# Reordering of the last groups' output transposes on the tensor engine and of the output-bias and second-normalisation work on GpSimd

A Trainium2 kernel in raw Bass, reviewed for correctness before it was run.

## The reference

~~~python
import numpy as np
import jax
import jax.numpy as jnp
def _softmax(x, axis=-1):
    return jax.nn.softmax(x, axis=axis)
def _gelu(x):
    return jax.nn.gelu(x, approximate=True)
def _silu(x):
    return jax.nn.silu(x)
def _sigmoid(x):
    return jax.nn.sigmoid(x)
def _layernorm(x, axis=-1, eps=1e-05):
    m = jnp.mean(x, axis=axis, keepdims=True)
    v = jnp.var(x, axis=axis, keepdims=True)
    return (x - m) / jnp.sqrt(v + eps)
def _scatter_add(tgt, idx, src, axis=0):
    return tgt.at[idx].add(src)
def _segment_sum(src, seg, n):
    return jax.ops.segment_sum(src, seg, n)
kernel_name = 'mk_audio_tower_d1_tok_audfeat512_r4_70044e'
def setup_inputs(seed: int=0):
    np.random.seed(seed)
    _w = jnp.asarray
    def _rec_inputs():
        import jax
        import jax.numpy as jnp
        _rk = jax.random.key(seed)
        x = 7.22013e-05 + 1.00017 * jax.random.normal(jax.random.fold_in(_rk, 1), (32, 750, 8), jnp.float32)
        return x
    x = _rec_inputs()
    def _L0_tok_setup():
        import jax, jax.numpy as jnp
        import numpy as np
        PATCH_LENGTH = 16
        STRIDE = 8
        D_MODEL = 128
        N_FEATURES = 8
        key = jax.random.key(seed)
        kx, kw, kb = jax.random.split(key, 3)
        x = jax.random.normal(kx, (64, 1024, N_FEATURES), dtype=jnp.float32)
        in_dim = PATCH_LENGTH * N_FEATURES
        bound = 1.0 / np.sqrt(in_dim)
        W = jax.random.uniform(kw, (in_dim, D_MODEL), dtype=jnp.float32, minval=-bound, maxval=bound)
        b = jax.random.uniform(kb, (D_MODEL,), dtype=jnp.float32, minval=-bound, maxval=bound)
        return {'x': x, 'W': W, 'b': b}
    _L0_tok_all = _L0_tok_setup()
    _L0_tok_in = {k: v for k, v in _L0_tok_all.items() if k in ('W', 'b')}
    del _L0_tok_all
    def _L0_attn_setup():
        import jax, jax.numpy as jnp
        import numpy as np
        S_DIM = 128
        E_DIM = 256
        SQRT_S = 128.0 ** 0.5
        EPS = 1e-05
        def _rope(x):
            S = x.shape[1]
            half = x.shape[-1] // 2
            pos = jnp.arange(S, dtype=jnp.float32)
            inv_freq = 10000.0 ** (jnp.arange(half, dtype=jnp.float32) / half)
            sinus = pos[:, None, None] * inv_freq[None, None, :]
            sin, cos = (jnp.sin(sinus), jnp.cos(sinus))
            x1, x2 = (x[..., :half], x[..., half:])
            return jnp.concatenate([x1 * cos - x2 * sin, x2 * cos + x1 * sin], axis=-1)
        key = jax.random.key(seed)
        ks = jax.random.split(key, 8)
        B, S, H = (64, 128, 128)
        uv_dim = 2 * E_DIM + S_DIM
        lim = (6.0 / (H + uv_dim)) ** 0.5
        return {'x': jax.random.normal(ks[0], (B, S, H), dtype=jnp.float32), 'ln_g': jnp.ones((1,), dtype=jnp.float32), 'uv_w': jax.random.uniform(ks[1], (uv_dim, H), minval=-lim, maxval=lim, dtype=jnp.float32), 'uv_b': jnp.zeros((uv_dim,), dtype=jnp.float32), 'gamma': jax.random.uniform(ks[2], (2, S_DIM), dtype=jnp.float32), 'beta': jax.random.uniform(ks[3], (2, S_DIM), dtype=jnp.float32), 'w_bias': jax.random.uniform(ks[4], (2 * S - 1,), dtype=jnp.float32), 'o_w': jax.random.normal(ks[5], (H, E_DIM), dtype=jnp.float32) * 0.02, 'o_b': jnp.zeros((H,), dtype=jnp.float32)}
    _L0_attn_all = _L0_attn_setup()
    _L0_attn_in = {k: v for k, v in _L0_attn_all.items() if k in ('ln_g', 'uv_w', 'uv_b', 'gamma', 'beta', 'w_bias', 'o_w', 'o_b')}
    del _L0_attn_all
    def _L0_ffn_setup():
        import jax, jax.numpy as jnp
        import numpy as np
        FP8_MAX = 448.0
        K, N = (128, 128)
        key = jax.random.key(seed)
        kx, kw = jax.random.split(key)
        x = jax.random.normal(kx, (8, 2048, K), dtype=jnp.float32)
        weight = jax.random.normal(kw, (K, N), dtype=jnp.float32) * 0.02
        return {'x': x, 'weight': weight}
    _L0_ffn_all = _L0_ffn_setup()
    _L0_ffn_in = {k: v for k, v in _L0_ffn_all.items() if k in ('weight',)}
    del _L0_ffn_all
    return {'x': x, 'L0_tok_W': _L0_tok_in['W'], 'L0_tok_b': _L0_tok_in['b'], 'L0_attn_ln_g': _L0_attn_in['ln_g'], 'L0_attn_uv_w': _L0_attn_in['uv_w'], 'L0_attn_uv_b': _L0_attn_in['uv_b'], 'L0_attn_gamma': _L0_attn_in['gamma'], 'L0_attn_beta': _L0_attn_in['beta'], 'L0_attn_w_bias': _L0_attn_in['w_bias'], 'L0_attn_o_w': _L0_attn_in['o_w'], 'L0_attn_o_b': _L0_attn_in['o_b'], 'L0_ffn_weight': _L0_ffn_in['weight']}
def reference(x, L0_tok_W, L0_tok_b, L0_attn_ln_g, L0_attn_uv_w, L0_attn_uv_b, L0_attn_gamma, L0_attn_beta, L0_attn_w_bias, L0_attn_o_w, L0_attn_o_b, L0_ffn_weight):
    import jax
    import jax.numpy as jnp
    def _L0_tok_ref(x, W, b):
        import jax, jax.numpy as jnp
        import numpy as np
        PATCH_LENGTH = 16
        STRIDE = 8
        D_MODEL = 128
        N_FEATURES = 8
        B, L, C = x.shape
        n_patches = (L - PATCH_LENGTH) // STRIDE + 1
        starts = jnp.arange(n_patches) * STRIDE
        idx = starts[:, None] + jnp.arange(PATCH_LENGTH)[None, :]
        patches = x[:, idx, :]
        patches = patches.reshape(B, n_patches, PATCH_LENGTH * C)
        out = jnp.einsum('bnk,kd->bnd', patches, W) + b
        return out
    def _L0_attn_ref(x, ln_g, uv_w, uv_b, gamma, beta, w_bias, o_w, o_b):
        import jax, jax.numpy as jnp
        import numpy as np
        S_DIM = 128
        E_DIM = 256
        SQRT_S = 128.0 ** 0.5
        EPS = 1e-05
        def _rope(x):
            S = x.shape[1]
            half = x.shape[-1] // 2
            pos = jnp.arange(S, dtype=jnp.float32)
            inv_freq = 10000.0 ** (jnp.arange(half, dtype=jnp.float32) / half)
            sinus = pos[:, None, None] * inv_freq[None, None, :]
            sin, cos = (jnp.sin(sinus), jnp.cos(sinus))
            x1, x2 = (x[..., :half], x[..., half:])
            return jnp.concatenate([x1 * cos - x2 * sin, x2 * cos + x1 * sin], axis=-1)
        B, S, H = x.shape
        norm = jnp.linalg.norm(x, axis=-1, keepdims=True) * H ** (-0.5)
        xn = x / jnp.maximum(norm, EPS) * ln_g
        act = jax.nn.silu(xn @ uv_w.T + uv_b)
        u = act[..., :E_DIM]
        v = act[..., E_DIM:2 * E_DIM]
        base = act[..., 2 * E_DIM:]
        base = base[:, :, None, :] * gamma + beta
        base = _rope(base)
        q, k = (base[:, :, 0, :], base[:, :, 1, :])
        qk = jnp.einsum('bsd,btd->bst', q, k)
        idx = jnp.arange(S)[None, :] - jnp.arange(S)[:, None] + (S - 1)
        qk = qk + w_bias[idx]
        kernel = jnp.square(jax.nn.relu(qk / SQRT_S))
        out = u * jnp.einsum('bst,bte->bse', kernel, v)
        out = out @ o_w.T + o_b
        return out + x
    def _L0_ffn_ref(x, weight):
        import jax, jax.numpy as jnp
        import numpy as np
        FP8_MAX = 448.0
        K, N = (128, 128)
        B, S, _ = x.shape
        x2d = x.reshape(-1, K)
        x_amax = jnp.max(jnp.abs(x2d))
        x_scale = FP8_MAX / jnp.maximum(x_amax, 1e-12)
        x_fp8 = jnp.clip(x2d * x_scale, -FP8_MAX, FP8_MAX).astype(jnp.float8_e4m3fn)
        w_amax = jnp.max(jnp.abs(weight))
        w_scale = FP8_MAX / jnp.maximum(w_amax, 1e-12)
        w_fp8 = jnp.clip(weight.T * w_scale, -FP8_MAX, FP8_MAX).astype(jnp.float8_e4m3fn)
        res = jnp.matmul(x_fp8.astype(jnp.float32), w_fp8.astype(jnp.float32).T)
        out = res * (1.0 / x_scale * (1.0 / w_scale))
        return out.reshape(B, S, N).astype(x.dtype)
    h = _L0_tok_ref(x, L0_tok_W, L0_tok_b)
    h = h + _L0_attn_ref(_layernorm(h, axis=-1), L0_attn_ln_g, L0_attn_uv_w, L0_attn_uv_b, L0_attn_gamma, L0_attn_beta, L0_attn_w_bias, L0_attn_o_w, L0_attn_o_b)
    h = h + _L0_ffn_ref(_layernorm(h, axis=-1), L0_ffn_weight)
    return h
_drawn_inputs = setup_inputs
def setup_inputs(seed=0):
    import zlib
    import numpy as np
    out = dict(_drawn_inputs(seed))
    spreads = {'L0_attn_uv_b': (0.0, 0.1), 'L0_attn_o_b': (0.0, 0.1)}
    factors = {'L0_attn_w_bias': 8.0}
    for name, (base, spread) in spreads.items():
        noise = np.random.default_rng([zlib.crc32(name.encode()), seed]).standard_normal(out[name].shape)
        drawn = base * np.exp(spread * noise) if base else spread * noise
        out[name] = jnp.asarray(drawn.astype(out[name].dtype))
    for name, factor in factors.items():
        out[name] = (out[name] * factor).astype(out[name].dtype)
    return out
~~~

## The kernel before

This version passed the check below.

Parts that the change does not touch are left out, as marked.

~~~python
import numpy as np
import concourse.bass as bass
import concourse.mybir as mybir
from concourse.alu_op_type import AluOpType as ALU
from contextlib import ExitStack
F32 = mybir.dt.float32
F32R = mybir.dt.float32r
BF16 = mybir.dt.bfloat16
I32 = mybir.dt.int32
ACT = mybir.ActivationFunctionType
AX = mybir.AxisListType.X
SEQS, FRAMES, CHANNELS = 32, 750, 8
PATCH, STRIDE = 16, 8
S = (FRAMES - PATCH) // STRIDE + 1
D = 128
E = 256
GB = 4
G = SEQS // GB
T = GB * S
TILE = (0, 128, T - 128)
NT = len(TILE)
REPEAT = 2 * 128 - TILE[2]
EPS = 1e-5
FP8_MAX = 448.0
EXPONENT_BITS = 0x7F800000
LEAST_EXPONENT = 2.0 ** -6
ROUNDER = 1.5 * 2.0 ** 20
ROUND_LEAST = ROUNDER * LEAST_EXPONENT
BY_ACT = 2
(C_BU0, C_BU1, C_BBASE, C_GQ, C_GK, C_BQ, C_BK, C_GQS, C_GKS, C_BQS, C_BKS, C_LNG, C_BBASES) = range(13)
NCOL = 13
R_B, R_OB, R_VB, NROW = 0, D, 2 * D, 2 * D + E
FILL = (5, 6, 6)
FOLD = 32
K_ID, K_COS, K_SIN, NCONST = 0, D, D + S, D + 2 * S
def build(nc, patches, tok_w, uv_t, o_t, ffn_w, cols, rows, bias_t, consts, out):
    ctx = ExitStack()
    with ctx:
        def sb(name, shape, dt=F32):
            return ctx.enter_context(nc.sbuf_tensor(name, shape, dt))
        def sem(name):
            return ctx.enter_context(nc.semaphore(name))
# ... lines 43 to 62 left out
        least = sb("least", [128, 1])
        ident = con[:, K_ID:K_ID + 128]
        xT = [sb(f"xT{p}", [D, T]) for p in (0, 1)]
        xn = [sb(f"xn{p}", [128, NT, D]) for p in (0, 1)]
# ... lines 67 to 77 left out
        prod = [sb(f"prod{p}", [128, 2, T]) for p in (0, 1)]
        yn = [sb(f"yn{p}", [128, NT, D]) for p in (0, 1)]
        ssum = sb("ssum", [S, T])
        hcur = [sb(f"hcur{p}", [128, NT * D]) for p in (0, 1)]
# ... lines 82 to 104 left out
        bank = [ctx.enter_context(nc.psum_tensor(f"bank{i}", [128, 512], F32)) for i in range(8)]
        h_ps, tr_ps, ring, kv_ps, so_ps = (bank[0], bank[4]), bank[1], bank[2:4], bank[5:7], bank[7]
        ffn_ps = [ring, kv_ps]
        x_in = [sem(f"x_in{p}") for p in (0, 1)]
# ... lines 109 to 119 left out
        wmax_part, wmax_all, xmax_part, xmax_all = (sem(n) for n in ("wmax_part", "wmax_all", "xmax_part", "xmax_all"))
        h_ready, xt_ready, ring_ready, qk_ready, kv_ready, o_ready, yt_ready, ffn_ready = (
            sem(n) for n in ("h_ready", "xt_ready", "ring_ready", "qk_ready", "kv_ready", "o_ready", "yt_ready", "ffn_ready"))
        res_ready, xn_ready, xnT_ready, silu_done, yT_ready, xs_ready, z_ready = (
            sem(n) for n in ("res_ready", "xn_ready", "xnT_ready", "silu_done", "yT_ready", "xs_ready",
                             "z_ready"))
        cos_ready, p_ready, pow1_ready, pow2_ready, kern_ready, yn_ready, out_ready = (
            sem(n) for n in ("cos_ready", "p_ready", "pow1_ready", "pow2_ready", "kern_ready", "yn_ready", "out_ready"))
        (raw1, mean1, guard1, powin1_ready, gain_ready, scale_ready, raw2, mean2, powin2_ready, offset2_ready,
         prod_ready, half_ready, rope_ready, h2_ready, h2_kept, sum_ready, low_ready, q_exp, q_magic, q_sum, yq_ready, scales_ready,
         out_scale_ready) = (
            sem(n) for n in ("raw1", "mean1", "guard1", "powin1_ready", "gain_ready", "scale_ready", "raw2", "mean2",
                             "powin2_ready", "offset2_ready", "prod_ready", "half_ready", "rope_ready", "h2_ready",
                             "h2_kept", "sum_ready", "low_ready", "q_exp", "q_magic", "q_sum", "yq_ready",
                             "scales_ready", "out_scale_ready"))
        amax_ready, last_ready = sem("amax_ready"), sem("last_ready")
        out_done = sem("out_done")
        block = ctx.enter_context(nc.Block())
        class Group:
# ... lines 139 to 145 left out
            def there(self):
                return not isinstance(self.n, int) or 0 <= self.n < G
            def first(self):
                return isinstance(self.n, int) and self.n == 0
            def late(self):
                return isinstance(self.n, int) and self.n >= G - 3
            def last(self):
                return isinstance(self.n, int) and self.n == G - 1
        def wait(eng, s, value):
            if not isinstance(value, int) or value > 0:
                eng.wait_ge(s, value)
        def wait_apart(eng, s, value, passed, count):
            if not isinstance(value, int):
                eng.wait_ge(passed, count)
            wait(eng, s, value)
        FIRST, LOOP_FROM, LOOP_TO = -3, 1, 5
# ... lines 162 to 169 left out
        def scores_bank(g):
            return h_ps[(g.n + 1) % 2] if g.late() else so_ps
        def store_tiles(eng, n):
            rows_of = h2[:, bass.ts(n, NT * D)].rearrange("p (j d) -> p j d", j=NT)
            eng.dma_start(out[n * T:n * T + 256, :].rearrange("(j p) d -> p j d", p=128),
                          rows_of[:, 0:2, :]).then_inc(out_done, 16)
        def store_ends(eng, q):
            rows_of = h2[:, bass.ts(q, 2 * NT * D)].rearrange("p (g j d) -> p g j d", g=2, j=NT)
            to = out[bass.ts(q, 2 * T), :].rearrange("(g t) d -> g t d", g=2)
            eng.dma_start(to[:, 256:T, :].rearrange("g t d -> t g d"), rows_of[REPEAT:128, :, 2, :]).then_inc(out_done, 16)
        def per_batch(ap, b):
            return ap[:, b * S:(b + 1) * S]
        def by_seq(ap):
            return ap.rearrange("p (b s) -> p b s", b=GB)
        def every_seq(ap, n=128):
            return ap.unsqueeze(1).to_broadcast([n, GB, S])
        @block.sync
        def _(sp):
            def load_x(g):
                sp.dma_start(xT[g.par][:, :], patches[:, bass.ts(g.n, T)]).then_inc(x_in[g.par], 16)
            load_x(Group(0, 0))
            sp.dma_start(rowf[:, :], rows).then_inc(row_in, 16)
            sp.dma_start(wuv[:, :], uv_t).then_inc(uv_in, 16)
            sp.dma_start(con[:, :], consts).then_inc(con_in, 16)
            load_x(Group(0, 1))
            sp.dma_start(col[:, :], cols).then_inc(col_in, 16)
            sp.dma_start(biasT[:, :], bias_t).then_inc(bias_in, 16)
            sp.dma_start(wo[:, :, :], o_t.rearrange("(c p) d -> p c d", p=128)).then_inc(wo_in, 16)
            sp.dma_start(obias[:, :], rows[R_OB * FOLD // NROW:(R_OB + D) * FOLD // NROW, :].rearrange("a b -> (a b)")
                         .unsqueeze(0).to_broadcast([128, D])).then_inc(obias_in, 16)
            sp.dma_start(wffn[:, :], ffn_w).then_inc(ffnw_in, 16)
            def step(k):
                g = k + 3
                if g.there() and g.c >= 2:
                    wait(sp, h_ready, g.n - 1)
                    load_x(g)
                g = k + 1
                if g.there() and not g.last():
                    wait(sp, silu_done, 5 * g.n + 1)
                    for lo, hi in ((0, 64), (64, 0)):
                        sp.dma_start(bswp[g.par][lo:lo + 64, :], base[g.par][hi:hi + 64, :]).then_inc(swapped[g.par], 16)
            steps(sp, step)
            for n in range(G - 2):
                sp.wait_ge(out_ready, n + 1)
                store_tiles(sp, n)
                if n % 2 == 1:
                    store_ends(sp, n // 2)
            sp.wait_ge(out_done, 3 * 16 * (G // 2))
        @block.tensor
        def _(pe):
            mm = nc.tensor.matmul
            def ring_use(g, j):
                wait(pe, silu_done, 5 * g.n + j - 1)
                return ring[(g.c + j) % 2]
            def split_product(to, w, x, first, last):
                mm(to, w[0], x[0], start=first, stop=False)
                mm(to, w[1], x[0], start=False, stop=False)
                return mm(to, w[0], x[1], start=False, stop=last)
            def project_features(g, j, lo):
                ps = ring_use(g, j)
                w = wuvh[:, lo:lo + 128], wuvl[:, lo:lo + 128]
                split_product(ps[:, 0:T], w, (xnTh[g.par][:, :], xnTl[g.par][:, :]), True, True).then_inc(ring_ready, 1)
            def keep_clock(bank_, times):
                for _ in range(times):
                    mm(bank_[:, :], zeros[:, 0:128], zeros[:, :], start=True, stop=True)
            pe.wait_ge(zeros_ready, 1)
            keep_clock(kv_ps[1], FILL[0])
            def scores(g):
                if g.there():
                    if g.late():
                        pe.wait_ge(res_ready, min(g.n + 2, G))
                    else:
                        wait(pe, h2_ready, g.n)
                    wait(pe, rope_ready, 2 * (g.n + 1))
                    for b in range(GB):
                        last = mm(per_batch(scores_bank(g)[0:S, :], b), per_batch(kT[g.par], b), per_batch(qT[g.par], b),
                                  start=True, stop=True)
                    last.then_inc(qk_ready, 1)
            def step(k):
                g = k + 1
                if g.there():
                    if g.c == 0:
                        pe.wait_ge(wuvl_ready, 1)
                    wait(pe, low_ready, g.n + 1)
                    project_features(g, 0, 2 * E)
                if g.last():
                    pe.wait_ge(wswp_ready, 1)
                    pe.wait_ge(res_ready, g.n)
                    split_product(scores_bank(g)[:, 0:T], (wswp[:, 0, :], wswp[:, 1, :]),
                                  (xnTh[g.par][:, :], xnTl[g.par][:, :]), True, True).then_inc(swp_ready, 1)
                g = k + 3
                if g.there():
                    ps = h_ps[g.par]
                    wait(pe, res_ready, g.n - 1)
                    to = ps[:, 0:NT * D].rearrange("p (j d) -> p j d", j=NT)
                    if g.first():
                        pe.wait_ge(ones_ready, 1)
                        pe.wait_ge(row1_in, 16)
                        mm(to, ones2[0:1, :].bitcast(F32), row1[:, :].unsqueeze(1).to_broadcast([1, NT, D]),
                           start=True, stop=False)
                        pe.wait_ge(tokw_in, 16)
                    wait(pe, x_in[g.par], 16 * (g.pair + 1))
                    for j, t0 in enumerate(TILE):
                        last = mm(ps[:, j * D:(j + 1) * D], xT[g.par][:, t0:t0 + 128], wtok[:, :],
                                  start=(j == 0 and not g.first()), stop=(g.first() and j == NT - 1))
                    if g.first():
                        last.then_inc(h_ready, 1)
                    else:
                        if g.c == 1:
                            pe.wait_ge(rows_ready, 2 * 16)
                        mm(to, ones2[:, :], row2[:, R_B:R_B + D].unsqueeze(1).to_broadcast([2, NT, D]),
                           start=False, stop=True).then_inc(h_ready, 1)
                if not k.last():
                    scores(k)
                g = k + 1
                if g.there():
                    for half in range(2):
                        ps = ring_use(g, 1 + half)
                        mm(ps[0:S, :].rearrange("p (b e) -> p b e", b=2), ones2[:, 0:S],
                           row2[:, R_VB:R_VB + E].unsqueeze(1).to_broadcast([2, 2, E]), start=True, stop=False)
                        for b2 in range(2):
                            b = 2 * half + b2
                            x = per_batch(xnTh[g.par], b), per_batch(xnTl[g.par], b)
                            last = split_product(ps[0:S, b2 * E:(b2 + 1) * E], x, (wuvh[:, E:2 * E], wuvl[:, E:2 * E]),
                                                 False, b2 == 1)
                        last.then_inc(ring_ready, 1)
                g = k + 2
                if g.there():
                    if g.c == 0:
                        keep_clock(kv_ps[1], FILL[1])
                        pe.wait_ge(con_in, 16)
                    wait(pe, xn_ready, g.n + 1)
                    for j, t0 in enumerate(TILE):
                        last = nc.tensor.transpose(tr_ps[:, t0:t0 + 128], xn[g.par][:, j, :], ident)
                    last.then_inc(xt_ready, 1)
                    if g.c == 0:
                        keep_clock(kv_ps[1], FILL[2])
                g = k
                if g.there():
                    wait(pe, silu_done, 5 * g.n + 3)
                    wait(pe, prod_ready, 2 * g.n)
                    wait(pe, kern_ready, g.n + 1)
                    for c in range(2):
                        for b in range(GB):
                            last = mm(per_batch(kv_ps[c], b), vv[g.par][:, b, c * 128:(c + 1) * 128],
                                      per_batch(kern[g.par], b), start=True, stop=True)
                        last.then_inc(kv_ready, 1)
                g = k + 1
                if g.last():
                    scores(g)
                if g.there():
                    for c in range(2):
                        project_features(g, 3 + c, c * 128)
                g = k
                if g.there():
                    if g.c == 0:
                        pe.wait_ge(wo_in, 16)
                    wait(pe, kern_ready, g.n + 1)
                    if g.late():
                        pe.wait_ge(h2_ready, g.n)
                    for c in range(2):
                        wait(pe, prod_ready, 2 * g.n + c + 1)
                        for j, t0 in enumerate(TILE):
                            last = mm(so_ps[:, j * D:(j + 1) * D], prod[g.par][:, c, t0:t0 + 128], wo[:, c, :],
                                      start=(j == 0 and c == 0), stop=(j == NT - 1 and c == 1))
                    last.then_inc(o_ready, 1)
                g = k + -1
                if g.there():
                    wait(pe, yn_ready, g.n + 1)
                    if (g + 3).there():
                        wait(pe, low_ready, g.n + 4)
                    else:
                        wait(pe, low_ready, G)
                        wait(pe, yT_ready, g.n)
                    for j, t0 in enumerate(TILE):
                        last = nc.tensor.transpose(tr_ps[:, t0:t0 + 128], yn[g.par][:, j, :], ident)
                    last.then_inc(yt_ready, 1)
            steps(pe, step)
            pe.wait_ge(wq_ready, 1)
            for q in range(G // 2):
                wait(pe, z_ready, 2 * (q - 1))
                pe.wait_ge(yq_ready, q + 1)
                for g in range(2):
                    if g == 1 and q == G // 2 - 1:
                        pe.wait_ge(yq_ready, q + 2)
                    for j, t0 in enumerate(TILE):
                        last = mm(ffn_ps[q % 2][g][:, j * D:(j + 1) * D], yq[q % 2][:, g * T + t0:g * T + t0 + 128],
                                  wq[:, :], start=True, stop=True)
                    last.then_inc(ffn_ready, 1)
        @block.scalar
        def _(act):
            run = nc.scalar.activation
            act.dma_start(row1[:, :], rows[0:D * FOLD // NROW, :].rearrange("a b -> (a b)").unsqueeze(0)).then_inc(row1_in, 16)
            act.dma_start(wtok[:, :], tok_w).then_inc(tokw_in, 16)
            act.wait_ge(warm_ready, 1)
            run(warm[:, 1:2], warm[:, 0:1], ACT.Silu)
            act.wait_ge(uv_in, 16)
            run(wuvh[:, :], wuv[:, :], ACT.Copy).then_inc(wuvh_ready, 1)
            def silu(g, j, to, src, **kw):
                wait(act, ring_ready, 5 * g.n + j + 1)
                run(to, src, ACT.Silu, **kw).then_inc(silu_done, 1)
            def swap_weights():
                for part, w in enumerate((wuvh, wuvl)):
                    for lo, hi in ((0, D // 2), (D // 2, 0)):
                        last = run(wswp[:, part, lo:lo + D // 2], w[:, 2 * E + hi:2 * E + hi + D // 2], ACT.Copy)
                last.then_inc(wswp_ready, 1)
            def transposed_output(g):
                if g.there():
                    wait(act, yt_ready, g.n + 1)
                    run(yT[:, bass.ts(g.n, T)], tr_ps[:, 0:T], ACT.Copy).then_inc(yT_ready, 1)
            def step(k):
                g = k + 1
                if g.there():
                    if g.c == 0:
                        act.wait_ge(col_in, 16)
                    wait(act, p_ready, g.n - 1)
                    silu(g, 0, base[g.par][:, :], ring[g.c % 2][:, 0:T], bias=col[:, C_BBASE:C_BBASE + 1])
                if g.last():
                    act.wait_ge(swp_ready, 1)
                    run(bswp[g.par][:, :], scores_bank(g)[:, 0:T], ACT.Silu,
                        bias=col[:, C_BBASES:C_BBASES + 1]).then_inc(swp_silu, 1)
                    transposed_output(k + -2)
                g = k + 2
                if g.there():
                    wait(act, scale_ready, g.n + 1)
                    wait(act, xt_ready, g.n - 1)
                    for j in range(NT):
                        last = run(xn[g.par][:, j, :], h_ps[g.par][:, j * D:(j + 1) * D], ACT.Identity,
                                   scale=rxg[:, j:j + 1], bias=nmrx[:, j:j + 1])
                    last.then_inc(xn_ready, 1)
                g = k + -1
                if g.there() and (g + 2).there():
                    wait(act, h2_ready, g.n + 1)
                    run(h2[:, bass.ts(g.n, NT * D)], hcur[g.par][:, :], ACT.Copy).then_inc(h2_kept, 1)
                g = k + 1
                if g.there():
                    wait(act, kv_ready, 2 * (g.n - 1))
                    for half in range(2):
                        silu(g, 1 + half, vv[g.par][:, 2 * half:2 * half + 2, :],
                             ring[(g.c + 1 + half) % 2][0:S, :].rearrange("p (b e) -> p b e", b=2))
                if isinstance(k.n, int) and k.n == LOOP_TO:
                    swap_weights()
                g = k + 2
                if g.there():
                    wait(act, xt_ready, g.n + 1)
                    run(xnTh[g.par][:, :], tr_ps[:, 0:T], ACT.Copy).then_inc(xnT_ready, 1)
                g = k + 1
                if g.there():
                    wait(act, prod_ready, 2 * (g.n - 1))
                    for c in range(2):
                        silu(g, 3 + c, uT[g.par][:, c, :], ring[(g.c + 3 + c) % 2][:, 0:T],
                             bias=col[:, C_BU0 + c:C_BU0 + c + 1])
                g = k + 2
                if g.there():
                    wait(act, resid_ready, g.n + 1)
                    for j in range(NT):
                        last = run(h2[:, bass.ds(g.n * (NT * D) + j * D, D)], h_ps[g.par][:, j * D:(j + 1) * D],
                                   ACT.Identity, scale=ra1[g.par][:, j:j + 1], bias=nmra[g.par][:, j:j + 1])
                    last.then_inc(res_ready, 1)
                if not (k + 2).last():
                    transposed_output(k + -1)
            steps(act, step)
            act.wait_ge(yT_ready, G)
            act.wait_ge(scales_ready, 1)
            def scale_in(q):
                y = yT[:, T:2 * T] if q == 0 else yT[:, bass.ts(q, 2 * T)]
                run(y, y, ACT.Copy, scale=xmag[:, 2:3]).then_inc(xs_ready, 1)
            def scale_out(q):
                for g in range(2):
                    n = 2 * q + g
                    act.wait_ge(ffn_ready, n + 1)
                    wait(act, out_ready, n - 1)
                    run(zz[g][:, :], ffn_ps[q % 2][g][:, 0:NT * D], ACT.Copy, scale=xmag[:, 4:5]).then_inc(z_ready, 1)
            def rounder(q):
                act.wait_ge(q_exp, q + 1)
                run(magic[q % 2][:, :], expn[q % 2][:, :].bitcast(F32), ACT.Relu, scale=ROUNDER,
                    bias=least[:, :]).then_inc(rest_ready, 1)
            for q in range(G // 2):
                scale_in(q)
            act.wait_ge(out_scale_ready, 1)
            act.wait_ge(yq_ready, 1)
            rounder(2)
            scale_out(0)
            act.wait_ge(yq_ready, 2)
            rounder(3)
            scale_out(1)
            scale_out(2)
            for n in (G - 2, G - 1):
                act.wait_ge(last_ready, n - (G - 2) + 1)
                store_tiles(act, n)
            store_ends(act, G // 2 - 1)
        @block.gpsimd
        def _(pool):
            nc.gpsimd.memset(warm[:, :], 0.0).then_inc(warm_ready, 1)
            nc.gpsimd.memset(expo[:, :], -0.5).then_inc(expo_ready, 1)
            pool.wait_ge(parts_ready, 1)
            for i in range(2):
                pool.dma_start(row2[i:i + 1, :], rowp[:, i, :]).then_inc(rows_ready, 16)
            pool.wait_ge(expo_ready, 1)
            pool.wait_ge(wuvh_ready, 1)
            nc.gpsimd.tensor_tensor(wuvl[:, :], wuv[:, :], wuvh[:, :].bitcast(F32), ALU.subtract).then_inc(wuvl_ready, 1)
            pool.wait_ge(con_in, 16)
            def cosines(g):
                if g.there():
                    wait(pool, silu_done, 5 * g.n + 1)
                    wait(pool, rope_ready, 2 * (g.n - 1))
                    nc.gpsimd.tensor_tensor(by_seq(pcos[g.par][:, :]), by_seq(base[g.par][:, :]),
                                            every_seq(con[:, K_COS:K_COS + S]), ALU.mult).then_inc(cos_ready, 1)
            def sines(g):
                if g.there():
                    if g.last():
                        pool.wait_ge(swp_silu, 1)
                    else:
                        wait(pool, swapped[g.par], 32 * (g.pair + 1))
                    nc.gpsimd.tensor_tensor(by_seq(psin[g.par][:, :]), by_seq(bswp[g.par][:, :]),
                                            every_seq(con[:, K_SIN:K_SIN + S]), ALU.mult).then_inc(p_ready, 1)
            def output_bias(g):
                if g.there():
                    if g.c == 0:
                        pool.wait_ge(obias_in, 16)
                    wait(pool, res_ready, g.n + 1)
                    h = h2[:, bass.ts(g.n, NT * D)].rearrange("p (j d) -> p j d", j=NT)
                    nc.gpsimd.tensor_tensor(h, h, obias[:, :].unsqueeze(1).to_broadcast([128, NT, D]),
                                            ALU.add).then_inc(biased_ready, 1)
            def second_powers(g):
                if g.there():
                    wait(pool, powin2_ready, g.n + 1)
                    if g.last():
                        pool.wait_ge(yn_ready, G - 1)
                    nc.gpsimd.tensor_tensor(rr2[:, :], powin2[:, :], expo[:, 0:NT], ALU.pow).then_inc(pow2_ready, 1)
            def second_output(g):
                if g.there():
                    wait_apart(pool, offset2_ready, g.n + 1, con_in, 16)
                    for j in range(NT):
                        last = nc.gpsimd.tensor_scalar(yn[g.par][:, j, :], hcur[g.par][:, j * D:(j + 1) * D],
                                                       rr2[:, j:j + 1], nmr2[:, j:j + 1], ALU.mult, ALU.add)
                    last.then_inc(yn_ready, 1)
            def first_powers(g):
                if g.there():
                    wait(pool, powin1_ready, g.n + 1)
                    if g.first():
                        nc.gpsimd.tensor_tensor(rr1[:, NT:], powin1[:, NT:], expo[:, NT:], ALU.pow).then_inc(pow0_ready, 1)
                        nc.gpsimd.tensor_tensor(rr1[:, 0:NT], powin1[:, 0:NT], expo[:, 0:NT], ALU.pow).then_inc(pow1_ready, 1)
                    else:
                        nc.gpsimd.tensor_tensor(rr1[:, :], powin1[:, :], expo[:, :], ALU.pow).then_inc(pow1_ready, 1)
            def step(k):
                cosines(k + 1)
                if (k + 1).last():
                    sines(k + 1)
                    output_bias(k)
                    second_powers(k + -1)
                else:
                    output_bias(k)
                    second_powers(k + -1)
                    sines(k + 1)
                if k.there():
                    second_output(k + -1)
                first_powers(k + 3)
                if k.first():
                    pool.wait_ge(wmax_part, 1)
                    nc.gpsimd.partition_all_reduce(wmag[:, 1:2], wmag[:, 0:1], 128,
                                                   bass.bass_isa.ReduceOp.max).then_inc(wmax_all, 1)
            steps(pool, step)
            pool.wait_ge(xmax_part, 1)
            nc.gpsimd.partition_all_reduce(xmag[:, 1:2], xmag[:, 0:1], 128, bass.bass_isa.ReduceOp.max).then_inc(xmax_all, 1)
            pool.wait_ge(q_magic, 2)
            nc.gpsimd.tensor_tensor(summed[1][:, :], yT[:, bass.ts(1, 2 * T)], magic[1][:, :], ALU.add).then_inc(sum1_ready, 1)
            pool.wait_ge(h2_kept, G - 2)
            for n in range(G - 2):
                pool.wait_ge(z_ready, n + 1)
                h = h2[:, bass.ts(n, NT * D)]
                nc.gpsimd.tensor_tensor(h, zz[n % 2][:, :], h, ALU.add).then_inc(out_ready, 1)
        @block.vector
        def _(dve):
            v = nc.vector
            done = [0]
            def link(ins):
                done[0] += 1
                ins.then_inc(setup, 1)
                dve.wait_ge(setup, done[0])
            v.memset(zeros[:, :], 0.0).then_inc(zeros_ready, 1)
            v.memset(ones2[:, :].bitcast(F32), 1.0).then_inc(ones_ready, 1)
            dve.wait_ge(row_in, 16)
            link(v.tensor_copy(rowp[:, 0, :], rowf[:, :]))
            v.tensor_tensor(rowp[:, 1, :], rowf[:, :], rowp[:, 0, :].bitcast(F32), ALU.subtract).then_inc(parts_ready, 1)
            v.memset(amax[:, G:G + 1], 1e-12)
            v.memset(least[:, :], -ROUND_LEAST)
            def ropes_of_beta():
                dve.wait_ge(col_in, 16)
                for t, b, bs in ((tq, C_BQ, C_BQS), (tk, C_BK, C_BKS)):
                    link(v.tensor_scalar(t[:, :], con[:, K_COS:K_COS + S], col[:, b:b + 1], None, ALU.mult))
                    link(v.scalar_tensor_tensor(t[:, :], con[:, K_SIN:K_SIN + S], col[:, bs:bs + 1], t[:, :],
                                                ALU.mult, ALU.add))
            def weight_maximum():
                dve.wait_ge(ffnw_in, 16)
                v.tensor_reduce(wmag[:, 0:1], wffn[:, :], AX, ALU.max, apply_absolute_value=True).then_inc(wmax_part, 1)
            def weight_scale():
                dve.wait_ge(wmax_all, 1)
                link(v.tensor_scalar(wmag[:, 5:6], wmag[:, 1:2], 1e-12, None, ALU.max))
                link(v.reciprocal(wmag[:, 6:7], wmag[:, 5:6]))
                link(v.tensor_scalar(wmag[:, 2:3], wmag[:, 6:7], FP8_MAX, None, ALU.mult))
                v.reciprocal(wmag[:, 3:4], wmag[:, 2:3])
            def scale_weight():
                link(v.tensor_scalar(wrnd[:, 0, :], wffn[:, :], wmag[:, 2:3], FP8_MAX, ALU.mult, ALU.min))
                v.tensor_scalar(wexp[:, :], wrnd[:, 0, :].bitcast(I32), EXPONENT_BITS, None,
                                ALU.bitwise_and).then_inc(wexp_ready, 1)
            def quantise_weight():
                dve.wait_ge(wexp_ready, 1)
                link(v.tensor_scalar(wrnd[:, 1, :], wexp[:, :].bitcast(F32), LEAST_EXPONENT, ROUNDER, ALU.max, ALU.mult))
                link(v.tensor_tensor(wrnd[:, 2, :], wrnd[:, 0, :], wrnd[:, 1, :], ALU.add))
                v.tensor_tensor(wq[:, :], wrnd[:, 2, :], wrnd[:, 1, :], ALU.subtract).then_inc(wq_ready, 1)
            def residual_gain(g):
                v.tensor_scalar(ra1[g.par][:, :], rr1[:, 0:NT], 1.0, None, ALU.add)
                v.scalar_tensor_tensor(nmra[g.par][:, :], mv1[:, :, 0], -1.0, rr1[:, 0:NT], ALU.mult, ALU.mult).then_inc(resid_ready, 1)
            def gate(g, c):
                if g.there():
                    wait(dve, silu_done, 5 * g.n + 5)
                    wait(dve, kv_ready, 2 * g.n + c + 1)
                    v.scalar_tensor_tensor(prod[g.par][:, c, :], kv_ps[c][:, 0:T], 1.0 / D, uT[g.par][:, c, :],
                                           ALU.mult, ALU.mult).then_inc(prod_ready, 1)
            def rotate(g, c):
                if g.there():
                    wait(dve, cos_ready, g.n + 1)
                    to, t, gg = ((qT, tq, C_GQ), (kT, tk, C_GK))[c]
                    v.scalar_tensor_tensor(by_seq(to[g.par][:, :]), by_seq(pcos[g.par][:, :]), col[:, gg:gg + 1],
                                           every_seq(t[:, :]), ALU.mult, ALU.add).then_inc(half_ready, 1)
            def rotate_rest(g):
                if g.there():
                    wait(dve, p_ready, g.n + 1)
                    for c, (to, gs) in enumerate(((qT, C_GQS), (kT, C_GKS))):
                        wait(dve, half_ready, 2 * g.n + c + 1)
                        v.scalar_tensor_tensor(to[g.par][:, :], psin[g.par][:, :], col[:, gs:gs + 1],
# ... lines 602 to 624 left out
            def second_offset(g):
                if g.there():
                    wait(dve, pow2_ready, g.n + 1)
                    v.scalar_tensor_tensor(nmr2[:, :], mv2[:, :, 0], -1.0, rr2[:, :],
                                           ALU.mult, ALU.mult).then_inc(offset2_ready, 1)
                    if not (g + 1).there():
                        wait(dve, offset2_ready, g.n + 1)
                        for j in range(NT):
                            last = v.tensor_scalar(yn[g.par][:, j, :], hcur[g.par][:, j * D:(j + 1) * D],
                                                   rr2[:, j:j + 1], nmr2[:, j:j + 1], ALU.mult, ALU.add)
                        last.then_inc(yn_ready, 1)
            def largest(g):
                if g.there():
                    wait(dve, yn_ready, g.n + 1)
                    v.tensor_reduce(amax[:, bass.ds(g.n, 1)], yn[g.par][:, :, :].rearrange("p j d -> p (j d)"), AX,
                                    ALU.max, apply_absolute_value=True).then_inc(amax_ready, 1)
            def scores_with_bias(g):
# ... lines 642 to 652 left out
            def gains(g):
                if g.there():
                    if g.c == 0:
                        dve.wait_ge(col_in, 16)
                        dve.wait_ge(pow0_ready, 1)
                    else:
                        wait(dve, pow1_ready, g.n + 1)
                    v.tensor_scalar(rxg[:, :], rr1[:, NT:], col[:, C_LNG:C_LNG + 1], None, ALU.mult).then_inc(gain_ready, 1)
# ... lines 661 to 687 left out
            def low_bits(g):
                if g.there():
                    wait(dve, xnT_ready, g.n + 1)
                    v.tensor_tensor(xnTl[g.par][:, :], tr_ps[:, 0:T], xnTh[g.par][:, :].bitcast(F32),
                                    ALU.subtract).then_inc(low_ready, 1)
            def step(k):
                join(k + -1)
# ... lines 695 to 769 left out
            def sums(q):
                if q < BY_ACT:
                    dve.wait_ge(q_magic, q + 1)
                    lacks = 0.0
                else:
                    dve.wait_ge(rest_ready, q - BY_ACT + 1)
                    lacks = ROUND_LEAST
                v.scalar_tensor_tensor(summed[q % 2][:, :], magic[q % 2][:, :], lacks, yT[:, bass.ts(q, 2 * T)],
                                       ALU.add, ALU.add).then_inc(q_sum, 1)
            def differences(q, lo, hi):
                lacks = 0.0 if q < BY_ACT else ROUND_LEAST
                v.scalar_tensor_tensor(yq[q % 2][:, lo:hi], summed[q % 2][:, lo:hi], lacks, magic[q % 2][:, lo:hi],
                                       ALU.subtract, ALU.subtract).then_inc(yq_ready, 1)
# ... lines 783 to 817 left out
def kernel(x, L0_tok_W, L0_tok_b, L0_attn_ln_g, L0_attn_uv_w, L0_attn_uv_b, L0_attn_gamma, L0_attn_beta,
# ... lines 819 to 845 left out
    args = [nc.dram_tensor(k, t.shape, F32, kind="ExternalInput").ap() for k, t in arrays.items()]
    out = nc.dram_tensor("out", (SEQS * S, D), F32, kind="ExternalOutput").ap()
# ... lines 848 to 851 left out
~~~

## The change

The change shortens the pipeline's tail. The tensor engine no longer waits for group 5's normalised output at the end of step 6; it transposes that group in step 7, after the last group's kernel-times-value products, so those products can start sooner. GpSimd adds the output bias of the last group one step earlier, and `second_powers` waits on `yn_ready` for each of the last three groups, so that `rr2` is not overwritten while it is still being read.

~~~diff
--- before.py
+++ after.py
@@ -244,8 +244,19 @@
                     for b in range(GB):
                         last = mm(per_batch(scores_bank(g)[0:S, :], b), per_batch(kT[g.par], b), per_batch(qT[g.par], b),
                                   start=True, stop=True)
                     last.then_inc(qk_ready, 1)
+            def transpose_output(g):
+                if g.there():
+                    wait(pe, yn_ready, g.n + 1)
+                    if (g + 3).there():
+                        wait(pe, low_ready, g.n + 4)
+                    else:
+                        wait(pe, low_ready, G)
+                        wait(pe, yT_ready, g.n)
+                    for j, t0 in enumerate(TILE):
+                        last = nc.tensor.transpose(tr_ps[:, t0:t0 + 128], yn[g.par][:, j, :], ident)
+                    last.then_inc(yt_ready, 1)
             def step(k):
                 g = k + 1
                 if g.there():
                     if g.c == 0:
@@ -313,8 +324,10 @@
                         for b in range(GB):
                             last = mm(per_batch(kv_ps[c], b), vv[g.par][:, b, c * 128:(c + 1) * 128],
                                       per_batch(kern[g.par], b), start=True, stop=True)
                         last.then_inc(kv_ready, 1)
+                if k.last():
+                    transpose_output(k + -2)
                 g = k + 1
                 if g.last():
                     scores(g)
                 if g.there():
@@ -332,19 +345,10 @@
                         for j, t0 in enumerate(TILE):
                             last = mm(so_ps[:, j * D:(j + 1) * D], prod[g.par][:, c, t0:t0 + 128], wo[:, c, :],
                                       start=(j == 0 and c == 0), stop=(j == NT - 1 and c == 1))
                     last.then_inc(o_ready, 1)
-                g = k + -1
-                if g.there():
-                    wait(pe, yn_ready, g.n + 1)
-                    if (g + 3).there():
-                        wait(pe, low_ready, g.n + 4)
-                    else:
-                        wait(pe, low_ready, G)
-                        wait(pe, yT_ready, g.n)
-                    for j, t0 in enumerate(TILE):
-                        last = nc.tensor.transpose(tr_ps[:, t0:t0 + 128], yn[g.par][:, j, :], ident)
-                    last.then_inc(yt_ready, 1)
+                if not (k + 1).last():
+                    transpose_output(k + -1)
             steps(pe, step)
             pe.wait_ge(wq_ready, 1)
             for q in range(G // 2):
                 wait(pe, z_ready, 2 * (q - 1))
@@ -493,10 +497,10 @@
                                             ALU.add).then_inc(biased_ready, 1)
             def second_powers(g):
                 if g.there():
                     wait(pool, powin2_ready, g.n + 1)
-                    if g.last():
-                        pool.wait_ge(yn_ready, G - 1)
+                    if g.late():
+                        pool.wait_ge(yn_ready, g.n)
                     nc.gpsimd.tensor_tensor(rr2[:, :], powin2[:, :], expo[:, 0:NT], ALU.pow).then_inc(pow2_ready, 1)
             def second_output(g):
                 if g.there():
                     wait_apart(pool, offset2_ready, g.n + 1, con_in, 16)
@@ -516,11 +520,13 @@
                 cosines(k + 1)
                 if (k + 1).last():
                     sines(k + 1)
                     output_bias(k)
+                    output_bias(k + 1)
                     second_powers(k + -1)
                 else:
-                    output_bias(k)
+                    if not k.last():
+                        output_bias(k)
                     second_powers(k + -1)
                     sines(k + 1)
                 if k.there():
                     second_output(k + -1)
~~~

## The check

The check is the build for the chip, then a run in the instruction-level simulator with its race detector on. The run must end, and the outputs must be finite and agree with the reference within bounds. The ways it can end:

A. it passes
B. a data race: two accesses to the same memory (SBUF, PSUM or DRAM) that nothing orders, a PSUM bank conflict among them
C. a semaphore race: a wait that different increments can meet, or an increment or clear that is not ordered with a wait and can change what the wait sees
D. deadlock or hang: instructions wait on each other for ever, whether the build finds the cycle, the simulator stops, or the run times out
E. NaN or inf turns up in an output or on the way
F. wrong values: finite, but they differ from the reference by more than the check allows
G. a read of memory that was never written or still holds another tile's data, or an access out of bounds
H. the build refuses the kernel: no space, an operand or instruction that the hardware rules do not allow, or a check of the builder such as low-precision accumulation
I. the chip stops the program with an error

## The review, before the run

Sizes: S = 92, T = 368, G = 8. The symbolic loop covers k = 1..4, taking `LOOP_TO` as its exclusive end. There `late()` and `last()` are false, so only the unrolled tail changes.

**Transpose coverage and order.** The tail call `if not (k + 1).last()` gives group 4 at k=5, nothing at k=6, group 6 at k=7 and group 7 at k=8. `if k.last()` gives group 5 at k=7, ahead of group 6. Each group is transposed once and in order, so `yt_ready` still counts groups. ACT consumes group 4 early in k=6, group 5 at the end of k=6, group 6 at k=7 and group 7 at k=8, which is the same order.

**Deadlock, the main suspicion.** ACT now stands at the end of its step 6 on `yt_ready` ≥ 6, until PE is midway through step 7.
- Before that point PE needs `silu_done` ≥ 38, `prod_ready` ≥ 14 and `kern_ready` ≥ 8.
- ACT has issued `silu(7, 3)` and `silu(7, 4)` by then, so `silu_done` reaches 40. ACT's remaining step work is only yT copies.
- PE's transpose of group 5 needs `yn_ready` ≥ 6 from Pool step 6, `low_ready` ≥ 8, and `yT_ready` ≥ 5 from ACT's early copy of group 4. None of these depends on PE step 7. Previously PE asked for the same values even earlier.
- Pool's early `output_bias(7)` waits for `res_ready` ≥ 8, produced at the end of ACT step 5. `sines(7)` comes before it and already waits for `swp_silu` from ACT step 6, so this wait cannot block.
- `second_powers` for 5, 6 and 7 waits for `yn_ready` ≥ 5, 6 and 7. Those are Pool's own `second_output(4)`, `(5)` and `(6)`, earlier in its stream.

**tr_ps (bank 1).** Only the transposes write it. Group 5 waits for `yT_ready` ≥ 5, group 6 for ≥ 6 and group 7 for ≥ 7, so ACT has drained the previous contents each time. `low_ready` ≥ 8 covers DVE's last read. No unordered bank access was found.

**yn[1].** PE now reads group 5 later, and DVE writes group 7 into the same buffer. The transpose precedes `o(7)` in PE order. `o_ready` = 8 gates the join of group 7, hence `powin2`, `pow2_ready` and DVE's write. The Trainium skill's TensorE page says matmuls complete in program order, which supports this chain. yn[0] for group 6 follows PE's unchanged transpose of group 4.

**rr2 and nmr2.** `second_output(5)` reads both. `second_powers(6)` overwrites `rr2` only after `pool.wait_ge(yn_ready, g.n)` with value 6. DVE overwrites `nmr2` after `pow2_ready` ≥ 7, which follows that wait.

**hcur[1], the least trusted place.** `biased_ready` = 8 used to follow `second_output(5)` in Pool's stream; now it precedes it. Join 7 therefore loses that ordering against Pool's read of hcur[1]. Another path remains: `yn_ready` 6, then PE's transpose of group 5, then `o(7)`, then `o_ready` 8, then the join. ACT's `h2_kept` copy of group 5 precedes the later group-7 silus, which PE waits for before `kv(7)`. The join's body is not shown, but it must consume `so_ps` and hence wait for `o_ready`.

**h2 slot 7.** ACT writes it, then `res_ready` ≥ 8, then Pool adds in place, then `biased_ready`. `output_bias(7)` runs once: k=6 adds it, and `if not k.last()` suppresses it at k=7.

**Other banks.** `kv_ps` is guarded by `prod_ready` ≥ 14 and `so_ps` by `h2_ready` ≥ 7. Neither relied on the moved transpose.

**Semaphore counts.** `yn_ready` takes increments 1..7 from Pool and 8 from DVE. DVE's comes after `pow2_ready` 8, which Pool issues after waiting for 7, so no wait can be met by the wrong increment.

**Build, shapes, numerics.** `k + -2` is already used on ACT. Operands, dtypes and arithmetic are unchanged, and nothing reads memory earlier than it is written.

Chances: A 91%, B 4%, C 1%, D 2%, E 0.3%, F 0.7%, G 0.4%, H 0.4%, I 0.2%.
Forecast: A

## The result

The version passed the check.

## An earlier try

An earlier version of this change failed with a data race:

~~~text
RaceCondition: Single-core race (core 0)
WRITE(rr2) without proper synchronization with prior op READ(rr2) which is Pool instruction #69, but this WRITE is only synchronized with Pool instructions through #68.
Prior Instruction I-1128 :  PL TensorScalarPtr wait:S[offset2_ready]>=6 out=[dt.float32@yn1_set:[[384, 128], [1, 128]]] in=[dt.float32@hcur1_set:[[384, 128], [1, 128]], dt.float32@rr2_set:[[3, 128], [1, 1]], dt.float32@nmr2_set:[[3, 128], [1, 1]]] op0=AluOpType.mult reverse0=False op1=AluOpType.add reverse1=False apply_transpose=False is_tensor_scalar_addr=False is_scalar_tensor_tensor=False is_tensor_tensor_scan=False negate_second_output=False 
Current Instruction I-1132 :  PL TensorTensor wait:S[powin2_ready]>=7 out=[dt.float32@rr2_set:[[3, 128], [1, 3]]] in=[dt.float32@powin2_set:[[3, 128], [1, 3]], dt.float32@expo_set:[[6, 128], [1, 3]]] op=AluOpType.pow  update:S[pow2_ready]++1
~~~

From that version to this one:

~~~diff
--- before.py
+++ after.py
@@ -492,20 +492,20 @@
                     if g.c == 0:
                         pool.wait_ge(obias_in, 16)
                     wait(pool, res_ready, g.n + 1)
                     h = h2[:, bass.ts(g.n, NT * D)].rearrange("p (j d) -> p j d", j=NT)
                     nc.gpsimd.tensor_tensor(h, h, obias[:, :].unsqueeze(1).to_broadcast([128, NT, D]),
                                             ALU.add).then_inc(biased_ready, 1)
             def second_powers(g):
                 if g.there():
                     wait(pool, powin2_ready, g.n + 1)
-                    if g.last():
-                        pool.wait_ge(yn_ready, G - 1)
+                    if g.late():
+                        pool.wait_ge(yn_ready, g.n)
                     nc.gpsimd.tensor_tensor(rr2[:, :], powin2[:, :], expo[:, 0:NT], ALU.pow).then_inc(pow2_ready, 1)
             def second_output(g):
                 if g.there():
                     wait_apart(pool, offset2_ready, g.n + 1, con_in, 16)
                     for j in range(NT):
                         last = nc.gpsimd.tensor_scalar(yn[g.par][:, j, :], hcur[g.par][:, j * D:(j + 1) * D],
                                                        rr2[:, j:j + 1], nmr2[:, j:j + 1], ALU.mult, ALU.add)
                     last.then_inc(yn_ready, 1)
             def first_powers(g):
~~~

## Which parts matter

Each of these was run through the same check:

- the change without its part at lines 336 to 346 (from `g = k + -1`) of the kernel before: failed with a data race ("PsumBankConflict: PSUM bank conflict (core 0): Activation READ(bank1) and the earlier PE WRITE(bank1) both use PSUM bank 1, partitions 0-31, and nothing orders them: the earlier instruction is PE instruction #419 and engine Activation is only synchronized with PE instructions through #408. Two engines may not access one 2048-byte PSUM bank within the same 32-partition quadrant at the same time, reads included and whether or not their bytes overlap (here partitions 0-127 on PE and 0-127 on Activation): the bank is one single-ported RAM per partition and t")
- the change without its part at lines 497 to 498 (from `if g.last():`) of the kernel before: failed with a data race ("RaceCondition: Single-core race (core 0) / WRITE(rr2) without proper synchronization with prior op READ(rr2) which is Pool instruction #69, but this WRITE is only synchronized with Pool instructions through #68. / Prior Instruction I-1128 :  PL TensorScalarPtr wait:S[offset2_ready]>=6 out=[dt.float32@yn1_set:[[384, 128], [1, 128]]] in=[dt.float32@hcur1_set:[[384, 128], [1, 128]], dt.float32@rr2_set:[[3, 128], [1, 1]], dt.float32@nmr2_set:[[3, 128], [1, 1]]] op0=AluOpType.mult reverse0=False op1=AluOpType.add reverse1=False apply_transpose=False is_tensor")

## Why

**rr2 on GpSimd.** This is one of the two places the runs decide. `second_output(5)` reads `rr2` in Pool step 6, and `second_powers(6)` overwrites it in Pool step 7. In the new order no other Pool instruction stands between them, because `output_bias(7)` moved up to step 6.

The earlier try kept `if g.last():`, so group 6 waited only for `powin2_ready`. The tool reported "WRITE(rr2) without proper synchronization with prior op READ(rr2)". Its waits name the trips. `offset2_ready` >= 6 belongs to `second_output(5)`; only the first of its three instructions carries that wait. `powin2_ready` >= 7 belongs to `second_powers(6)`. Standing in one Pool stream did not count as order.

The cure is `if g.late():` with `pool.wait_ge(yn_ready, g.n)`. For group 6 the value is 6, which only `last.then_inc(yn_ready, 1)` of `second_output(5)` brings. Leaving out this part alone brought back the same race.

**Why the old order was safe.** The likely path, inferred because DVE's step body is left out above:
- PE waited for `yn_ready` >= 6 at the end of step 6, before group 7's products into `kv_ps` in step 7.
- `gate(7, c)` on DVE waits for those products through `kv_ready`.
- If that gate precedes the update of `powin2_ready` to 7, the write of `rr2` was ordered by the detour.

Moving group 5's transpose behind the products cuts this path. Group 4's transpose keeps its place at the end of PE step 5, so by the same reading the new wait for group 5 is probably spare. Removing it for group 5 alone was not run. Group 7's wait is old.

**tr_ps, bank 1.** Each group must be transposed exactly once. `if not (k + 1).last()` skips group 5 at k=6, and `if k.last()` supplies it at k=7 ahead of group 6.

Without the part that replaces the old inline block, group 5 is transposed at k=6 and again at k=7. The `yt_ready` counts then become 6 and 7 for group 5, and 8 for group 6. The duplicate waits only for `yT_ready` >= 5, ACT's copy of group 4, so nothing holds it until ACT has read the first transpose of group 5. The report names PE instruction #419 with ACT synchronized through #408; the eleven instructions after #408 fit the eight `kv_ps` products and the three duplicate transposes that follow the first transpose of group 5. The duplicate's increment would also meet ACT's wait for group 6, which asks for 7, too early. That run failed with a conflict between "Activation READ(bank1) and the earlier PE WRITE(bank1)".

In the passing version `wait(pe, yT_ready, g.n)` holds the transposes of groups 5, 6 and 7 until ACT has drained the previous group, and `wait(pe, low_ready, G)` covers DVE's last read.

**yn[1] and hcur[1].** Group 5's transpose reads `yn[1]`, and group 7 uses both buffers again. The transpose stands before `last.then_inc(o_ready, 1)` for group 7 in PE order, so a join that waits for that count comes after it. For Pool's read of `hcur[1]` a second path is the new wait: `yn_ready` 6, `pow2_ready` 7, then `second_offset(6)` on DVE. The join's body and DVE's step order are left out above, so which path the detector used is open. Placing the transpose after group 7's output products was not run.

**h2 slot 7.** The bias is added in place. It is added at k=6 and suppressed at k=7 by `if not k.last():`. Adding it twice would give wrong values; not run.

**Progress.** ACT waits at the end of its step 6 for `yt_ready` >= 6. PE's route there in step 7 needs `silu_done` >= 38, and ACT has already reached 40.

## On a chip

No run on a chip is shown, so neither the gain from the shorter tail nor the outcome on silicon is settled. The reuse of `yn[1]` and `hcur[1]` leans partly on matmuls completing in program order, which the Trainium skill's page "TensorE: Matmul & The Clock Gate" states. A bank clash that slipped past the simulator would raise a hardware error rather than stall, and can return wrong data, according to the skill's page "PSUM — Partial Sum Buffer".

## The review in hindsight

The forecast was right. The deciding step was on `rr2`: the review did not accept Pool's stream order. It tied the overwrite to `pool.wait_ge(yn_ready, g.n)` "with value 6", which is exactly the wait whose absence failed in the earlier try.

The transpose count was also decisive. Listing the groups trip by trip showed each once and in order, so that "`yt_ready` still counts groups". The run with the old inline block left in transposes group 5 twice and failed on bank 1.

One thing was left unsaid. The review did not ask what had ordered `second_output(5)` before `second_powers(6)` in the old version, so it did not say that moving PE's transpose most likely made the new Pool wait necessary. It named `hcur[1]` as the least trusted place, while the runs show `rr2` and bank 1 as the places that depend on the changed lines. Its path for `hcur[1]` rests on a join whose body is left out, and it said so.

## What to carry to other kernels

When an instruction that waits on a semaphore is moved later, list what the instructions it used to precede were ordering for other engines. A buffer that seems unrelated may have been protected only by that detour. On GpSimd, where no detour through other engines orders it, give a reuse of a small buffer a wait on the reader's semaphore or an explicit drain, since the race detector did not accept stream order. When a block moves to another trip, check that it runs exactly once per group, because a duplicate may overwrite a buffer whose reader it does not wait for, and its extra increment can let a counting wait pass a group early.
